# A change to a kernel

A Trainium2 kernel in Tile for eight cores. Each change is traced through the code before it is run; then its result is given, and at the end why.

## The inputs

From the reference program:

~~~python
kernel_name = 'mk_prb_d1_jaxref_r8_12fb4c'
~~~

The reference program's inputs, by name, type and shape, before any split over the cores:

~~~text
L0_attn_x: bfloat16 [32, 256, 128]
L0_attn_Wq: bfloat16 [128, 128]
L0_attn_bq: bfloat16 [128]
L0_attn_Wk: bfloat16 [128, 128]
L0_attn_bk: bfloat16 [128]
L0_attn_Wv: bfloat16 [128, 128]
L0_attn_bv: bfloat16 [128]
L0_attn_Wo: bfloat16 [128, 128]
L0_attn_norm_w: bfloat16 [8]
L0_ffn_router_w: bfloat16 [4, 128]
L0_ffn_rn_g: bfloat16 [128]
L0_ffn_rn_b: bfloat16 [128]
L0_ffn_w1: bfloat16 [4, 128, 256]
L0_ffn_ln_g: bfloat16 [4, 256]
L0_ffn_ln_b: bfloat16 [4, 256]
L0_ffn_w2: bfloat16 [4, 256, 128]
L0_ffn_on_g: bfloat16 [128]
L0_ffn_on_b: bfloat16 [128]
~~~

## The kernel

This version passes the check below. Parts that the changes do not touch are left out, as marked.

~~~python
import numpy as np
import ml_dtypes
from concourse import mybir
A = mybir.ActivationFunctionType
O = mybir.AluOpType
AX = mybir.AxisListType
F32 = mybir.dt.float32
BF = mybir.dt.bfloat16
U32 = mybir.dt.uint32
EPS = 1e-5
PARTS = [[(0, 2)], [(0, 2)], [(0, 2)], [(0, 1), (1, 2)]]
EPS_RMS = 8.0 * float(np.finfo(np.float32).eps)
SEM = {"PE": 0.2, "ACT": 0.13, "DVE": 0.13, "POOL": 0.1, "SP": 2.3, "QACT": 2.3, "QPOOL": 2.6}
START = {"POOL": 1.25, "DVE": 0.6, "ACT": 2.5, "PE": 0.4, "SP": 7.2}
BANKS = {"S": 2, "Z": 1, "G": 3}
BONUS = {}
CHOICE = {}
def input_shard_spec():
    return {"L0_attn_x": (("core_a", "core_b", "hbm"), None, None)}
class Bank:
    def __init__(self, kind):
        self.kind, self.ap, self.left, self.used = kind, None, 0, {}
class Op:
    def __init__(self, name, alts, r, w, bank, bonus, lat):
        self.name, self.alts, self.r, self.w, self.bank = name, alts, r, w, bank
        self.bonus, self.lat = bonus, lat
        self.preds, self.succs = set(), set()
class Plan:
    def __init__(self):
        self.ops = []
    def add(self, name, alts, r=(), w=(), bank=None, bonus=0.0, lat=None):
        if isinstance(alts, tuple):
            alts = [alts]
        self.ops.append(Op(name, alts, list(r), list(w), bank, bonus, lat))
    def order(self, aps):
# ... lines 36 to 59 left out
        def lat(o, eng):
            return SEM[eng] if o.lat is None else o.lat
# ... lines 62 to 68 left out
        slots = {k: [(0.0, ap) for ap in v] for k, v in aps.items()}
        waiting = {i: len(o.preds) for i, o in enumerate(ops)}
        ready = {i: 0.0 for i, n in waiting.items() if n == 0}
        done = []
        while ready:
# ... lines 74 to 81 left out
                    def at(a, t=t, o=o):
                        return max([t, free.get(a[0], 0.0)] + [v for k, v in o.bank.used.items() if k != a[0]])
                else:
                    def at(a, t=t):
                        return max(t, free.get(a[0], 0.0))
# ... lines 87 to 107 left out
            for j in sorted(o.succs):
                ready_at[j] = max(ready_at.get(j, 0.0), end + lat(o, eng))
                waiting[j] -= 1
                if waiting[j] == 0:
                    ready[j] = ready_at[j]
        assert len(done) == len(ops), [o.name for i, o in enumerate(ops) if waiting[i]]
        return sorted(done, key=lambda d: (d[0], d[1]))
def _tables():
# ... lines 116 to 142 left out
def kernel(tc, ins, outs):
    nc = tc.nc
    V, S, G, T, SP = nc.vector, nc.scalar, nc.gpsimd, nc.tensor, nc.sync
# ... lines 146 to 152 left out
    add = plan.add
    with tc.sbuf_pool(name="cst", bufs=1) as cp, tc.psum_pool(name="ps", bufs=1) as pp:
        def sb(name, shape, dt=BF):
            return cp.tile(shape, dt, name=name)
# ... lines 157 to 159 left out
        aps = {
            "S": [pp.tile([128, 1024], F32, name="sc%d" % i) for i in range(BANKS["S"])],
            "Z": [pp.tile([128, 512], F32, name="z%d" % i) for i in range(BANKS["Z"])],
            "G": [pp.tile([128, 512], F32, name="g%d" % i) for i in range(BANKS["G"])],
# ... lines 164 to 169 left out
        C = sb("C", [128, ncst])
        def c(k):
            return C[:, off[k][0] : off[k][1]]
# ... lines 173 to 178 left out
        w1, w1r = sb("w1", [128, 4, 256]), sb("w1r", [128, 4, 256])
        lng = sb("lng", [128, 1024])
        w2 = sb("w2", [128, 8, 128])
        ongb = sb("ongb", [128, 2, 128])
        rwT = sb("rwT", [128, 4])
        def load(q, key, dst, src):
            eng = {"SP": SP, "QACT": S, "QPOOL": G}[q]
            eng.dma_start(out=dst, in_=src)
        def col(k):
            return ins[k][:].unsqueeze(1)
        load("SP", "x0", x_sb[:, 0:1, :], xr[:, 0:1, :])
        load("QACT", "C1", C[:, 0:c1], ctab[:, 0:c1])
        load("SP", "Wk", wn[:, 1, :], ins["L0_attn_Wk"][:, :])
        load("QACT", "Wq", wn[:, 0, :], ins["L0_attn_Wq"][:, :])
        load("SP", "bk", cols[:, 1:2], col("L0_attn_bk"))
        load("QACT", "bq", cols[:, 0:1], col("L0_attn_bq"))
        load("SP", "nw", cols[:, 3:4], ins["L0_attn_norm_w"][:].partition_broadcast(16).unsqueeze(2))
        load("SP", "C2", C[:, c1:ncst], ctab[:, c1:ncst])
        load("SP", "x1", x_sb[:, 1:2, :], xr[:, 1:2, :])
        load("SP", "x2", x_sb[:, 2:4, :], xr[:, 2:4, :])
        load("SP", "Wv", wn[:, 2, :], ins["L0_attn_Wv"][:, :])
        load("SP", "bv", cols[:, 2:3], col("L0_attn_bv"))
        load("SP", "w1", w1[:], ins["L0_ffn_w1"].rearrange("e d h -> d e h"))
        load("SP", "w1r", w1r[:], ins["L0_ffn_w1"][:, 0, :].partition_broadcast(128))
        load("SP", "Wo", wn[:, 3, :], ins["L0_attn_Wo"][:, :])
        load("SP", "lng", lng[:], ins["L0_ffn_ln_g"].rearrange("e h -> (e h)").partition_broadcast(128))
        load("SP", "w2", w2[:].rearrange("p (e j) d -> p e (j d)", j=2), ins["L0_ffn_w2"].rearrange("e (p j) d -> p e (j d)", j=2))
        load("SP", "ongb", ongb[:, 0, :], ins["L0_ffn_on_g"][:].partition_broadcast(128))
        load("SP", "ongb", ongb[:, 1, :], ins["L0_ffn_on_b"][:].partition_broadcast(128))
        lands = {
            "x0": 2.45, "C1": 2.95, "Wk": 3.2, "Wq": 3.7, "bk": 3.8, "bq": 4.3, "nw": 4.7, "C2": 5.1, "x1": 5.4, "x2": 5.9,
            "Wv": 6.1, "bv": 6.3, "w1": 7.1, "w1r": 7.9, "Wo": 8.1, "lng": 8.9, "w2": 9.7, "ongb": 10.1,
        }
        for k, t in lands.items():
            add("load_" + k, ("IN_" + k, 0.0, lambda: None), w=[k], lat=t)
        for i, (k, dst, src) in enumerate((
            ("g", cols[:, 4:5], col("L0_ffn_rn_g")),
            ("b", cols[:, 5:6], col("L0_ffn_rn_b")),
            ("r", rwT[:], ins["L0_ffn_router_w"].rearrange("e d -> d e")),
        )):
            add("ld" + k, [
                ("POOL", 0.7, lambda dst=dst, src=src: G.dma_start(out=dst, in_=src)),
                ("SP", 0.45, lambda dst=dst, src=src: SP.dma_start(out=dst, in_=src)),
            ], w=["rwT" if k == "r" else "gb" + k], lat=2.4)
        allones, mean128 = sb("allones", [128, 128]), sb("mean128", [128, 128])
        add("ones", ("POOL", 0.15, lambda: G.memset(allones[:], 1.0)), w=["allones"])
        add("mean128", ("POOL", 0.15, lambda: G.memset(mean128[:], 1.0 / 128.0)), w=["mean128"])
        cg = sb("cg", [128, 8, 128])
        km = sb("km", [128, 4, 1024])
        for h in range(2):
            def zero(E, h=h):
                return lambda: E.memset(km[:, 2 * h : 2 * h + 2, :].rearrange("p a b -> p (a b)").bitcast(U32), 0)
            add("z_km%d" % h, [("POOL", 0.9, zero(G)), ("DVE", 1.1, zero(V))], w=["km%d_%d" % (b, g) for b in range(4) for g in (2 * h, 2 * h + 1)])
        add("z_cg", [
            ("POOL", 0.46, lambda: G.memset(cg[:].rearrange("p a b -> p (a b)").bitcast(U32), 0)),
            ("DVE", 0.56, lambda: V.memset(cg[:].rearrange("p a b -> p (a b)").bitcast(U32), 0)),
        ], w=["cgz"])
        e0f = sb("e0f", [128, 2], F32)
        add("e0", ("DVE", 0.07, lambda: V.tensor_copy(e0f[:], c("e0"))), r=["C1"], w=["e0"])
        st, mv = sb("st", [128, 8, 6], F32), sb("mv", [128, 8, 2], F32)
        mean, var = mv[:, :, 0], mv[:, :, 1]
        rstd = sb("rstd", [128, 8], F32)
        xn, xT, xnT = sb("xn", [128, 8, 128]), sb("xT", [128, 1024]), sb("xnT", [128, 1024])
        def rsqrt(dst, src):
            S.activation(dst, src, A.Ln, bias=eps_c)
            S.activation(dst, dst, A.Exp, scale=-0.5)
        def tokmajor(t):
            return t.rearrange("p (b q j) -> p b j q", j=2, q=128)
        def tok(ap, t):
            return ap[:, (t // 2) * 256 + t % 2 : (t // 2) * 256 + 256 : 2]
        def bn(b):
            def f():
                for t in (2 * b, 2 * b + 1):
                    V.bn_stats(st[:, t, :], xv[:, t, :])
                for t in (2 * b, 2 * b + 1):
                    V.bn_aggr(mv[:, t, :], st[:, t, :])
            add("bn%d" % b, ("DVE", 0.61, f), r=["x%d" % min(b, 2)], w=["mv%d" % b])
        def ln(b):
            ts = slice(2 * b, 2 * b + 2)
            if b == 0:
                bn(0)
            if b == 0:
                add("rstd0", ("ACT", 0.43, lambda: rsqrt(rstd[:, ts], var[:, ts])), r=["mv0"], w=["rstd0"])
            bk = Bank("G")
            def tr():
                pt = bk.ap[:, 0:128].bitcast(BF)
                for j in range(2):
                    T.transpose(pt[:, j * 128 : j * 128 + 128], xn[:, 2 * b + j, :], ident)
            def src():
                return bk.ap[:, 0:128].bitcast(BF).rearrange("p (j q) -> p j q", j=2)
            dst = xnT[:, b * 256 : b * 256 + 256].rearrange("p (q j) -> p j q", j=2)
            for t in (2 * b, 2 * b + 1):
                def xn_(E, t=t):
                    return lambda: E.tensor_scalar(xn[:, t, :], xv[:, t, :], mv[:, t, 0:1], rstd[:, t : t + 1], op0=O.subtract, op1=O.mult)
                add("xn%d" % t, [("DVE", 0.22, xn_(V)), ("POOL", 0.78, xn_(G))],
                    r=["rstd%d" % b], w=["xn%d" % t])
            add("xntr%d" % b, ("PE", 0.22, tr), r=["xn%d" % (2 * b), "xn%d" % (2 * b + 1), "C1"], w=["pxn%d" % b], bank=bk)
            add("xnT%d" % b, [
                ("ACT", 0.45, lambda: S.activation(dst, src(), A.Identity, bias=e0f[:, 0:1], scale=e0f[:, 1:2])),
                ("DVE", 0.45, lambda: V.tensor_scalar(dst, src(), e0f[:, 1:2], e0f[:, 0:1], op0=O.mult, op1=O.add)),
            ], r=["pxn%d" % b, "e0"], w=["xnT%d" % b], bank=bk)
        def xt_half(hf):
            bk = Bank("G")
            def tr():
                pt = bk.ap[:, 0:256].bitcast(BF)
                for t in range(4):
                    T.transpose(pt[:, t * 128 : t * 128 + 128], xv[:, 4 * hf + t, :], ident)
            add("xttr%d" % hf, ("PE", 0.44, tr), r=(["x0", "x1"] if hf == 0 else ["x2"]) + ["C1"], w=["pxt%d" % hf], bank=bk)
            dst = tokmajor(xT[:, hf * 512 : hf * 512 + 512])
            def src():
                return bk.ap[:, 0:256].bitcast(BF).rearrange("p (b j q) -> p b j q", b=2, j=2)
            add("xT%d" % hf, [("ACT", 0.48, lambda: S.copy(dst, src())), ("DVE", 0.6, lambda: V.tensor_copy(dst, src()))], r=["pxt%d" % hf], w=["xT%d" % hf], bank=bk)
        wp, wT = sb("wp", [128, 3, 128]), sb("wT", [128, 6, 128])
        nw, rtab = sb("nw", [128, 2], F32), sb("rtab", [128, 512])
        def wprep(i, k):
            def f(E):
                return lambda: E.tensor_tensor(wp[:, i, :], wn[:, i, :], wn[:, i, 0:1].to_broadcast([128, 128]), op=O.subtract)
            add("ws" + k, [("DVE", 0.2, f(V)), ("POOL", 0.42, f(G))], r=["W" + k], w=["ws" + k])
            add("wb" + k, [
                ("DVE", 0.07, lambda: V.tensor_copy(wp[:, i, 0:1], cols[:, i : i + 1])),
                ("POOL", 0.13, lambda: G.tensor_copy(wp[:, i, 0:1], cols[:, i : i + 1])),
            ], r=["ws" + k, "b" + k], w=["wb" + k])
            bk = Bank("G")
            n = 1 if k == "v" else 2
            def tr():
                pt = bk.ap[:, 0:128].bitcast(BF)
                for j in range(n):
                    T.transpose(pt[:, j * 128 : j * 128 + 128], wp[:, i, :], c("perm") if j else ident)
            add("wtr" + k, ("PE", 0.11 * n, tr), r=["wb" + k, "C1"], w=["pw" + k], bank=bk)
            dst = wT[:, 2 * i : 2 * i + n, :].rearrange("p i d -> p (i d)")
            def src():
                return bk.ap[:, 0:128].bitcast(BF)[:, 0 : n * 128]
            add("wT" + k, [
                ("DVE", 0.07 + 0.07 * n, lambda: V.tensor_copy(dst, src())),
                ("ACT", 0.06 + 0.107 * n, lambda: S.copy(dst, src())),
            ], r=["pw" + k], w=["wT" + k], bank=bk)
        def woprep():
            bk = Bank("G")
            add("wtro", ("PE", 0.11, lambda: T.transpose(bk.ap[:, 0:64].bitcast(BF), wn[:, 3, :], ident)), r=["Wo", "C1"], w=["pwo"], bank=bk)
            add("wTo", [
                ("ACT", 0.17, lambda: S.copy(wT[:, 5, :], bk.ap[:, 0:64].bitcast(BF))),
                ("DVE", 0.14, lambda: V.tensor_copy(wT[:, 5, :], bk.ap[:, 0:64].bitcast(BF))),
            ], r=["pwo"], w=["wTo"], bank=bk)
        def tables():
            bk = Bank("G")
            def f():
                T.matmul(bk.ap[:, 0:1], ident, cols[:, 3:4])
                T.matmul(bk.ap[:, 1:2], c("perm"), cols[:, 3:4])
            add("nwm", ("PE", 0.06, f), r=["nw", "C1"], w=["pnw"], bank=bk)
            add("nwc", ("DVE", 0.07, lambda: V.tensor_copy(nw[:], bk.ap[:, 0:2])), r=["pnw"], w=["nwf"], bank=bk)
            for i, k in enumerate(("cos", "sin")):
                add("rtab" + k, [
                    ("ACT", 0.4, lambda i=i, k=k: S.activation(rtab[:, i * 256 : i * 256 + 256], c(k), A.Copy, scale=nw[:, i : i + 1])),
                    ("DVE", 0.2, lambda i=i, k=k: V.tensor_scalar(rtab[:, i * 256 : i * 256 + 256], c(k), nw[:, i : i + 1], None, op0=O.mult)),
                ], r=["nwf", "C2"], w=["rtab" + k])
        qm, kT = sb("qm", [128, 4, 1024]), sb("kT", [128, 1024])
        rr, vs = sb("rr", [128, 8, 2, 16], F32), sb("vs", [128, 8, 128])
        allsq, late = {}, []
        def qkv(b):
            sl = slice(b * 256, b * 256 + 256)
            sqs = {}
            for k in "kq":
# ... lines 341 to 343 left out
                sq = sqs[k] = sb("sq%s%d" % (k, b), [128, 256])
                def mm(bk=bk, i=i):
                    for j in range(2):
                        T.matmul(bk.ap[:, j * 256 : j * 256 + 256], wT[:, 2 * i + j, :], xnT[:, sl])
                add("%sp%d" % (k, b), ("PE", 0.44 if b < 2 else 0.28, mm), r=["wT" + k, "xnT%d" % b], w=["p%s%d" % (k, b)], bank=bk)
                add("%st%d" % (k, b), ("DVE", 0.6, lambda bk=bk, t12=t12: V.tensor_tensor(t12[:], bk.ap[:], rtab[:], op=O.mult)),
                    r=["p%s%d" % (k, b), "rtabcos", "rtabsin"], w=["t%s%d" % (k, b)], bank=bk)
                add("sq%s%d" % (k, b), ("ACT", 0.27, lambda bk=bk, sq=sq: S.activation(sq[:], bk.ap[:, 0:256], A.Square)),
                    r=["p%s%d" % (k, b)], w=["sq%s%d" % (k, b)], bank=bk)
                if k == "k":
                    add("ka%d" % b, [
                        ("DVE", 0.2, lambda t12=t12: V.tensor_tensor(kT[:, sl], t12[:, 0:256], t12[:, 256:512], op=O.add)),
                        ("POOL", 0.63, lambda t12=t12: G.tensor_tensor(kT[:, sl], t12[:, 0:256], t12[:, 256:512], op=O.add)),
                    ],
                        r=["tk%d" % b], w=["kT%d" % b])
                    for g in range(4):
# ... lines 360 to 363 left out
                                ("DVE", 0.135, lambda g=g, rw=rw: V.tensor_copy(km[rw, g, sl], kT[rw, sl])),
                                ("POOL", 0.34, lambda g=g, rw=rw: G.tensor_copy(km[rw, g, sl], kT[rw, sl])),
# ... lines 366 to 370 left out
                                ("DVE", 0.135, lambda g=g, rw=rw: V.tensor_copy(km[rw, g, sl], kT[rw, sl])),
                                ("POOL", 0.34, lambda g=g, rw=rw: G.tensor_copy(km[rw, g, sl], kT[rw, sl])),
                            ]
                        add("km%d_%d" % (b, g), alts, r=["kT%d" % b], w=["km%d_%d" % (b, g)])
                else:
                    qr = sb("qr%d" % b, [128, 256])
                    add("qa%d" % b, [
                        ("DVE", 0.2, lambda t12=t12, qr=qr: V.tensor_tensor(qr[:], t12[:, 0:256], t12[:, 256:512], op=O.add)),
                        ("POOL", 0.63, lambda t12=t12, qr=qr: G.tensor_tensor(qr[:], t12[:, 0:256], t12[:, 256:512], op=O.add)),
                    ],
                        r=["tq%d" % b], w=["qr%d" % b])
                    add("qm%d" % b, ("DVE", 0.6, lambda qr=qr: V.tensor_tensor(
                        qm[:, :, sl].rearrange("p m (s i) -> p m s i", i=8),
                        qr[:].rearrange("p (s i) -> p s i", i=8).unsqueeze(1).to_broadcast([128, 4, 32, 8]),
                        c("hm").rearrange("p (m i) -> p m i", m=4).unsqueeze(2).to_broadcast([128, 4, 32, 8]),
                        op=O.mult)), r=["qr%d" % b, "C2"], w=["qm%d" % b])
            allsq.update({(k, b): sqs[k] for k in "kq"})
            bk2 = Bank("G")
            grp = [2, 3] if b == 3 else [b]
            def mmk():
                for n, bb in enumerate(grp):
                    for i, k in enumerate("qk"):
                        for t in range(2):
                            T.matmul(bk2.ap[:, n * 64 + t * 32 + i * 16 : n * 64 + t * 32 + i * 16 + 16], allsq[k, bb][:, t * 128 : t * 128 + 128], c("hones"))
            r = rr[:, 2 * b : 2 * b + 2]
            def rcp():
                g, n = (rr[:, 4:8], 4) if b == 3 else (r, 2)
                S.activation(g, bk2.ap[:, 0 : 32 * n].rearrange("p (t i h) -> p t i h", t=n, i=2), A.Ln, bias=epsr_c)
                S.activation(g, g, A.Exp, scale=-1.0)
            if b != 2:
                add("pk%d" % b, ("PE", 0.13 * len(grp), mmk), r=["sq%s%d" % (k, bb) for k in "kq" for bb in grp] + ["C2"], w=["pk%d" % b], bank=bk2)
                def rcp_dve():
                    g, n = (rr[:, 4:8], 4) if b == 3 else (r, 2)
                    V.tensor_scalar(g, bk2.ap[:, 0 : 32 * n].rearrange("p (t i h) -> p t i h", t=n, i=2), EPS_RMS, None, op0=O.add)
                    V.reciprocal(g, g)
                add("rr%d" % b, [("ACT", 0.46, rcp), ("DVE", 0.65 if b < 3 else 1.1, rcp_dve)], r=["pk%d" % b], w=["rr%d" % bb for bb in grp], bank=bk2)
            if b >= 2:
                late.append(lambda: vproj(b))
            else:
                vproj(b)
        def vproj(b):
            r = rr[:, 2 * b : 2 * b + 2]
            bk3 = Bank("G")
            def mmv():
                for t in range(2):
                    T.matmul(bk3.ap[:, t * 128 : t * 128 + 128], xnT[:, (2 * b + t) * 128 : (2 * b + t + 1) * 128], wT[:, 4, :])
            add("pv%d" % b, ("PE", 0.14, mmv), r=["xnT%d" % b, "wTv"], w=["pv%d" % b], bank=bk3)
            add("vs%d" % b, ("DVE", 0.34, lambda: V.tensor_tensor(
                vs[:, 2 * b : 2 * b + 2, :].rearrange("p t (h i) -> p t h i", h=16),
                bk3.ap[:, 0:256].rearrange("p (t h i) -> p t h i", t=2, h=16),
                r[:, :, 1, :].unsqueeze(3).to_broadcast([128, 2, 16, 8]), op=O.mult)),
                r=["pv%d" % b, "rr%d" % b], w=["vs%d" % b], bank=bk3)
        NP = 24
        causal = sb("causal", [128, 128])
        add("causal1", [("POOL", 0.15, lambda: G.memset(causal[:], 1.0)), ("DVE", 0.12, lambda: V.memset(causal[:], 1.0))], w=["causal"])
        add("causal2", ("POOL", 0.25, lambda: G.affine_select(
            causal[:], causal[:], [[1, 128]], O.is_ge, 0.0, base=0, channel_multiplier=-1)), r=["causal"], w=["causal"])
        Pt = [sb("P%d" % i, [128, 8, 128]) for i in range(NP)]
        zT = sb("zT", [128, 1024])
        npt = [0]
        def attn(b):
            zb = Bank("Z")
            Pk = {}
            def scores(kc, qc, g2):
                n = npt[0] % NP
                npt[0] += 1
                P, pkey = Pt[n], "P%d" % n
                bk = Bank("S")
                def mm():
                    for gi in range(2):
                        T.matmul(
                            bk.ap[:, gi * 512 : gi * 512 + 512].rearrange("p (m q) -> p m q", m=4),
                            km[:, 2 * g2 + gi, (2 * b + kc) * 128 : (2 * b + kc + 1) * 128],
                            qm[:, :, (2 * b + qc) * 128 : (2 * b + qc + 1) * 128],
                        )
                tag = "%d_%d%d%d" % (b, kc, qc, g2)
                add("sc" + tag, ("PE", 0.75 if b == 0 else 0.54, mm), r=["qm%d" % b] + ["km%d_%d" % (b, 2 * g2 + i) for i in range(2)], w=["s" + tag], bank=bk)
                add("sq" + tag, ("ACT", 0.905, lambda: S.activation(
                    P[:], bk.ap[:].rearrange("p (m q) -> p m q", m=8), A.Square)), r=["s" + tag], w=[pkey], bank=bk)
                if kc == qc:
                    add("mk" + tag, [
                        ("POOL", 1.03, lambda: G.affine_select(P[:], P[:], [[0, 8], [1, 128]], O.is_ge, 0.0, base=0, channel_multiplier=-1)),
                        ("DVE", 0.6, lambda: V.tensor_tensor(P[:], P[:], causal[:].unsqueeze(1).to_broadcast([128, 8, 128]), op=O.mult)),
                    ], r=[pkey, "causal"], w=[pkey])
                Pk[kc, qc, g2] = P, pkey
            def pv(qc, g2):
                def mm():
                    for hh in range(8):
                        h = 8 * g2 + hh
                        for kc in range(qc + 1):
                            T.matmul(
                                zb.ap[:, qc * 128 + 8 * h : qc * 128 + 8 * h + 8],
                                Pk[kc, qc, g2][0][:, hh, :],
                                vs[:, 2 * b + kc, 8 * h : 8 * h + 8],
                                start=kc == 0,
                                stop=kc == qc,
                            )
                add("pv%d_%d%d" % (b, qc, g2), ("PE", 0.2 * (qc + 1), mm),
                    r=["vs%d" % b] + [Pk[kc, qc, g2][1] for kc in range(qc + 1)], w=["z%d_%d%d" % (b, qc, g2)], bank=zb)
            for a in ((0, 0, 0), (0, 0, 1), (1, 1, 0), (1, 1, 1), (0, 1, 0), (0, 1, 1)):
                scores(*a)
            pv(0, 0)
            pv(0, 1)
            pv(1, 0)
            pv(1, 1)
            zs = sb("zs%d" % b, [128, 2, 128])
            def zp():
                return zb.ap[:, 256:384].bitcast(BF)
            dst = zT[:, b * 256 : b * 256 + 256]
            for n, (lo, hi) in enumerate(PARTS[b]):
                tag = "%d_%d" % (b, n)
                sc, sp = slice(lo, hi), slice(lo * 128, hi * 128)
                w = (hi - lo) / 2.0
                add("zs" + tag, ("DVE", 0.06 + 0.28 * w, lambda sc=sc, sp=sp, lo=lo, hi=hi: V.tensor_tensor(
                    zs[:, sc, :].rearrange("p t (h i) -> p t h i", h=16),
                    zb.ap[:, sp].rearrange("p (t h i) -> p t h i", t=hi - lo, h=16),
                    rr[:, 2 * b + lo : 2 * b + hi, 0, :].unsqueeze(3).to_broadcast([128, hi - lo, 16, 8]), op=O.mult)),
                    r=["z%d_%d%d" % (b, i, j) for i in range(lo, hi) for j in range(2)] + ["rr%d" % b], w=["zs" + tag], bank=zb)
                def tr(lo=lo, hi=hi):
                    for qc in range(lo, hi):
                        T.transpose(zp()[:, qc * 128 : qc * 128 + 128], zs[:, qc, :], ident)
                add("ztr" + tag, ("PE", 0.14 * w, tr), r=["zs" + tag], w=["pzt" + tag], bank=zb)
                add("zT" + tag, [
                    ("ACT", 0.06 + 0.21 * w, lambda sp=sp: S.copy(dst[:, sp], zp()[:, sp])),
                    ("DVE", 0.06 + 0.14 * w, lambda sp=sp: V.tensor_copy(dst[:, sp], zp()[:, sp])),
                ], r=["pzt" + tag], w=["zT" + tag], bank=zb)
        w1c, w1g, gm = sb("w1c", [128, 4, 256]), sb("w1g", [128, 1024]), sb("gm", [128, 4, 128])
        def w1prep():
            w1d, w1s = sb("w1d", [128, 4, 256]), sb("w1s", [128, 4], F32)
            for e in range(4):
                add("w1d%d" % e, ("DVE", 0.335, lambda e=e: V.scalar_tensor_tensor(
                    w1d[:, e, :], w1[:, e, :], 1.0, w1r[:, e, :], op0=O.mult, op1=O.subtract, accum_out=w1s[:, e : e + 1])),
                    r=["w1", "w1r"], w=["w1d%d" % e])
            add("w1m", [
                ("DVE", 0.07, lambda: V.tensor_scalar(w1s[:], w1s[:], -1.0 / 256.0, None, op0=O.mult)),
                ("POOL", 0.15, lambda: G.tensor_scalar(w1s[:], w1s[:], -1.0 / 256.0, None, op0=O.mult)),
                ("ACT", 0.1, lambda: S.mul(w1s[:], w1s[:], -1.0 / 256.0)),
            ], r=["w1d%d" % e for e in range(4)], w=["w1s"])
            for e in range(4):
                add("w1c%d" % e, [
                    ("DVE", 0.2, lambda e=e: V.tensor_scalar(w1c[:, e, :], w1d[:, e, :], w1s[:, e : e + 1], None, op0=O.add)),
                    ("ACT", 0.28, lambda e=e: S.activation(w1c[:, e, :], w1d[:, e, :], A.Identity, bias=w1s[:, e : e + 1])),
                ], r=["w1s", "w1d%d" % e], w=["w1c%d" % e])
            add("w1g", [
                ("POOL", 2.07, lambda: G.tensor_tensor(w1g[:], w1c[:].rearrange("p e h -> p (e h)"), lng[:], op=O.mult)),
                ("DVE", 0.61, lambda: V.tensor_tensor(w1g[:], w1c[:].rearrange("p e h -> p (e h)"), lng[:], op=O.mult)),
            ],
                r=["w1c%d" % e for e in range(4)] + ["lng"], w=["w1ga"])
            add("lnb", ("SP", 0.56, lambda: SP.dma_start(
                out=w1g[0:1, :], in_=ins["L0_ffn_ln_b"].rearrange("e h -> (e h)").unsqueeze(0))), r=["w1ga"], w=["w1g"])
            w1t = sb("w1t", [128, 8, 128])
            bk, bk2 = Bank("G"), Bank("G")
            def tr():
                for i in range(8):
                    T.transpose(bk.ap[:].bitcast(BF)[:, i * 128 : i * 128 + 128],
                                w1c[:].rearrange("p e (j h) -> p (e j) h", j=2)[:, i, :], ident)
            add("w1tr", ("PE", 0.86, tr), r=["w1c%d" % e for e in range(4)], w=["pw1t"], bank=bk)
            add("w1t", [
                ("ACT", 0.9, lambda: S.copy(w1t[:].rearrange("p a b -> p (a b)"), bk.ap[:].bitcast(BF))),
                ("DVE", 0.6, lambda: V.tensor_copy(w1t[:].rearrange("p a b -> p (a b)"), bk.ap[:].bitcast(BF))),
            ], r=["pw1t"], w=["w1t"], bank=bk)
            def mm():
                for e in range(4):
                    for j in range(2):
                        T.matmul(bk2.ap[:, e * 128 : e * 128 + 128], w1t[:, 2 * e + j, :], w1t[:, 2 * e + j, :], start=j == 0, stop=j == 1)
            add("gmm", ("PE", 0.86, mm), r=["w1t"], w=["pgm"], bank=bk2)
            add("gm", [
                ("ACT", 0.48, lambda: S.activation(gm[:].rearrange("p a b -> p (a b)"), bk2.ap[:], A.Copy, scale=1.0 / 256.0)),
                ("DVE", 0.6, lambda: V.tensor_scalar(gm[:].rearrange("p a b -> p (a b)"), bk2.ap[:], 1.0 / 256.0, None, op0=O.mult)),
            ],
                r=["pgm"], w=["gm"], bank=bk2)
        gw = sb("gw", [128, 8, 4], F32)
        def router():
            def dve(name, dur, f, r, w):
                add(name, ("DVE", dur, lambda: f(V)), r=r, w=w)
            def two(name, dur, pool, f, r, w):
                add(name, [("DVE", dur, lambda: f(V)), ("POOL", pool, lambda: f(G))], r=r, w=w)
            wr, colf, whl = sb("wr", [128, 4], F32), sb("colf", [128, 2], F32), sb("whl", [128, 12])
            two("colf", 0.07, 0.13, lambda E: E.tensor_copy(colf[:], cols[:, 4:6]), ["gbg", "gbb"], ["colf"])
            two("wr", 0.13, 0.2, lambda E: E.tensor_scalar(wr[:], rwT[:], colf[:, 0:1], None, op0=O.mult), ["colf", "rwT"], ["wr"])
            two("wh", 0.07, 0.13, lambda E: E.tensor_copy(whl[:, 0:4], wr[:]), ["wr"], ["wh"])
            two("wl", 0.07, 0.2, lambda E: E.tensor_tensor(whl[:, 4:8], wr[:], whl[:, 0:4], op=O.subtract), ["wr", "wh"], ["wl"])
            two("wb", 0.13, 0.2, lambda E: E.tensor_scalar(whl[:, 8:12], rwT[:], colf[:, 1:2], None, op0=O.mult), ["colf", "rwT"], ["wbb"])
            bk = Bank("G")
            def mm():
                for t in range(8):
                    T.matmul(bk.ap[:, t * 8 : t * 8 + 8], tok(xT, t), whl[:, 0:8])
                T.matmul(bk.ap[:, 64:76], allones[:], whl[:])
            add("plog", ("PE", 0.3, mm), r=["xT0", "xT1", "wh", "wl", "wbb", "allones"], w=["plog"], bank=bk)
            lg = sb("lg", [128, 76], F32)
            add("lg", [
                ("DVE", 0.14, lambda: V.tensor_copy(lg[:], bk.ap[:, 0:76])),
# ... lines 563 to 566 left out
            def bt(ap):
                return ap.unsqueeze(2).to_broadcast([128, 8, 4])
            def be(ap):
                return ap.unsqueeze(1).to_broadcast([128, 8, 4])
# ... lines 571 to 604 left out
        cdr = [nc.dram_tensor("cdr%d" % i, [8, 512], BF) for i in range(2)]
        Cb = [sb("Cb%d" % i, [128, 4, 512]) for i in range(2)]
        def var_half(hf):
# ... lines 608 to 614 left out
                add("gx%d_%d" % (hf, e), ("DVE", 0.6, lambda bk=bk, e=e: V.tensor_tensor(gx[:, e, :], bk.ap[:], xnT[:, sl], op=O.mult)),
                    r=["pg%d_%d" % (hf, e)] + xk, w=["gx%d_%d" % (hf, e)], bank=bk)
            bk2, bk3 = Bank("G"), Bank("G")
            def mm():
                for e in range(4):
                    for t in range(4):
                        T.matmul(bk2.ap[:, t * 4 + e : t * 4 + e + 1], tok(gx[:, e, :], t), c("ones"))
            v = vr[:, 4 * hf : 4 * hf + 4, :]
            add("vv%d" % hf, ("PE", 0.45, mm), r=["gx%d_%d" % (hf, e) for e in range(4)], w=["pvv%d" % hf], bank=bk2)
            add("vm%d" % hf, ("DVE", 0.08, lambda: V.tensor_scalar(
                v, bk2.ap[:, 0:16].rearrange("p (t e) -> p t e", e=4), 0.0, None, op0=O.max)), r=["pvv%d" % hf], w=["vr%d" % hf], bank=bk2)
            add("vq%d" % hf, ("ACT", 0.43, lambda: rsqrt(v, v)), r=["vr%d" % hf], w=["vr%d" % hf])
            add("cgc%d" % hf, ("DVE", 0.09, lambda: V.tensor_tensor(
                cg[:, 4 * hf : 4 * hf + 4, 0:4], v, gw[:, 4 * hf : 4 * hf + 4, :], op=O.mult)), r=["vr%d" % hf, "gw", "cgz"], w=["cgc%d" % hf])
            def tr():
                for t in range(4):
                    T.transpose(bk3.ap[:, 0:256].bitcast(BF)[:, t * 128 : t * 128 + 128], cg[:, 4 * hf + t, :], ident)
            def src():
                return bk3.ap[0:8, 0:256].bitcast(BF).rearrange("p (b j q) -> p b j q", b=2, j=2)
            add("ctr%d" % hf, ("PE", 0.28, tr), r=["cgc%d" % hf, "cgg"], w=["pct%d" % hf], bank=bk3)
# ... lines 635 to 641 left out
        m1, m2 = sb("m1", [128, 8, 128]), sb("m2", [128, 8, 128])
        so, mo, ro = sb("so", [128, 8, 6], F32), sb("mo", [128, 8, 2], F32), sb("ro", [128, 8], F32)
        def moe_half(hf):
            sl = slice(hf * 512, hf * 512 + 512)
            xk = ["xnT%d" % (2 * hf), "xnT%d" % (2 * hf + 1)]
            R = sb("R%d" % hf, [128, 8, 512])
# ... lines 648 to 650 left out
                    ("DVE", 0.335, lambda he=he, e=e: V.tensor_tensor(he[:], Cb[hf][:, e, :], xnT[:, sl], op=O.mult)),
                    ("POOL", 1.12, lambda he=he, e=e: G.tensor_tensor(he[:], Cb[hf][:, e, :], xnT[:, sl], op=O.mult)),
# ... lines 653 to 661 left out
                        ("DVE", 0.6, lambda bk=bk, i=i: V.tensor_scalar(R[:, i, :], bk.ap[:], 0.0, None, op0=O.max)),
# ... lines 663 to 665 left out
        def norm_batch(hf, b, R):
            bk = Bank("G")
            for j in range(2):
                t = 2 * b + j
                def mm(t=t, j=j):
                    for i in range(8):
                        T.matmul(bk.ap[:, j * 128 : j * 128 + 128], tok(R[:, i, :], t - 4 * hf), w2[:, i, :], start=i == 0, stop=i == 7)
                add("po%d" % t, ("PE", 0.54, mm), r=["R%d_%d" % (hf, i) for i in range(8)] + ["w2"], w=["po%d" % t], bank=bk)
            def bns():
                for j in range(2):
                    V.bn_stats(so[:, 2 * b + j, :], bk.ap[:, j * 128 : j * 128 + 128])
                for j in range(2):
                    V.bn_aggr(mo[:, 2 * b + j, :], so[:, 2 * b + j, :])
            def sub():
                for j in range(2):
                    t = 2 * b + j
                    V.scalar_tensor_tensor(m1[:, t, :], bk.ap[:, j * 128 : j * 128 + 128], mo[:, t, 0:1], ongb[:, 0, :], op0=O.subtract, op1=O.mult)
            ts = slice(2 * b, 2 * b + 2)
            add("bno%d" % b, ("DVE", 0.61, bns), r=["po%d" % (2 * b), "po%d" % (2 * b + 1)], w=["mo%d" % b], bank=bk)
            add("m1%d" % b, ("DVE", 0.52, sub), r=["mo%d" % b, "ongb"], w=["m1%d" % b], bank=bk)
            if b >= 2:
                add("ro%d" % b, ("ACT", 0.43, lambda: rsqrt(ro[:, ts], mo[:, ts, 1])), r=["mo%d" % b], w=["ro%d" % b])
            elif b == 1:
                add("ro1", ("ACT", 0.43, lambda: rsqrt(ro[:, 0:4], mo[:, 0:4, 1])), r=["mo0", "mo1"], w=["ro0", "ro1"])
        def out_batch(b, cc):
            bk = Bank("G")
            def pre():
                pa = bk.ap[:, 0:256]
                T.matmul(pa, ident, x_sb[:, b, :], start=True, stop=False)
                T.matmul(pa, ident, xn[:, 2 * b : 2 * b + 2, :].rearrange("p j d -> p (j d)"), start=False, stop=False)
                T.matmul(pa, ident, m2[:, 2 * b : 2 * b + 2, :].rearrange("p j d -> p (j d)"), start=False, stop=False)
                T.matmul(pa.rearrange("p (j d) -> p j d", j=2), mean128[:], ongb[:, 1:2, :].to_broadcast([128, 2, 128]), start=False, stop=False)
            def scale_dve():
                for t in (2 * b, 2 * b + 1):
                    V.tensor_scalar(m2[:, t, :], m1[:, t, :], ro[:, t : t + 1], None, op0=O.mult)
            def scale_act():
                for t in (2 * b, 2 * b + 1):
                    S.activation(m2[:, t, :], m1[:, t, :], A.Copy, scale=ro[:, t : t + 1])
            def scale_pool():
                G.tensor_tensor(m2[:, 2 * b : 2 * b + 2, :], m1[:, 2 * b : 2 * b + 2, :],
                                ro[:, 2 * b : 2 * b + 2].unsqueeze(2).to_broadcast([128, 2, 128]), op=O.mult)
            add("m2%d" % b, [("DVE", 0.34, scale_dve), ("POOL", 0.66, scale_pool), ("ACT", 0.38, scale_act)], r=["m1%d" % b, "ro%d" % b], w=["m2%d" % b])
            add("pre%d" % b, ("PE", 0.53, pre), r=["ongb", "mean128", "m2%d" % b, "xn%d" % (2 * b), "xn%d" % (2 * b + 1), "zs%d_0" % b], w=["pre%d" % b], bank=bk)
            for n, (lo, hi) in enumerate(PARTS[b]):
                tag = "%d_%d" % (b, n)
                pr = slice(64 * lo, 64 * hi)
                def zo(pr=pr, n=n):
                    for j in range(2):
                        T.matmul(bk.ap[pr, j * 128 : j * 128 + 128], zT[:, b * 256 + 2 * pr.start + j : b * 256 + 2 * pr.stop : 2], wT[:, 5, :],
                                 start=False, stop=j == 1)
                add("pa" + tag, ("PE", 0.15, zo), r=["zT" + tag, "wTo", "pre%d" % b], w=["pa" + tag], bank=bk)
                add("os" + tag, [
                    ("DVE", 0.33, lambda pr=pr: V.tensor_copy(osb[b][pr, :], bk.ap[pr, 0:256])),
                    ("ACT", 0.27, lambda pr=pr: S.copy(osb[b][pr, :], bk.ap[pr, 0:256])),
                ], r=["pa" + tag], w=["os" + tag], bank=bk)
                i = slots.index((b, n))
                def send(pr=pr, i=i):
                    inc = cc.remote_dma_broadcast_einops(every[i][:], osb[b][pr, :], remote_sem=cc.sems[i], repeat="R p f -> S p R f")
                    cc.wait_inc(cc.sems[i], inc, acquire=[every[i][:]])
                def store(pr=pr, i=i):
                    SP.dma_start(
                        out=out[:, 2 * pr.start : 2 * pr.stop, :].rearrange("(r b) (p j) d -> b p r (j d)", b=4, j=2)[b], in_=every[i][:])
                w = (hi - lo) / 2.0
                add("send" + tag, ("POOL", 0.06, send), r=["os" + tag], w=["sent%d" % i, "sends"], lat=0.4)
                add("bc" + tag, ("DMA", 1.46 * w, lambda: None), r=["sent%d" % i], w=["got%d" % i], lat=0.31)
                add("out" + tag, ("SP", 0.4, store), r=["got%d" % i], w=["out%d" % i], lat=0.7)
                add("od" + tag, ("DMA", 1.56 * w, lambda: None), r=["out%d" % i], w=["od%d" % i], lat=0.9)
        with tc.collective(replica_groups=[list(range(8))], shared_outs=[e[:] for e in every], sems=len(slots)) as cc:
            for b in (1, 2, 3):
                bn(b)
# ... lines 736 to 763 left out
~~~

## The check

Each version is built for the chip and then run in the instruction-level simulator with its race detector on. The run must end, and the outputs must be finite and agree with the reference within bounds. A version can fail by a data race, a semaphore race, a deadlock, NaN or inf, wrong values, a read of memory that it has not written, or a refusal by the build. The simulator fills memory that was never written with NaN and refuses most reads of bytes that still belong to an earlier tile. Tile gives a tile its slot at its first write; tiles of one tag take their slots in the order in which the code first writes them, while other ready work may be reordered; a deadlock over slots is found when the kernel is built.

## Change 1, to the kernel above

~~~diff
--- before.py
+++ after.py
@@ -206,8 +206,8 @@
         load("SP", "ongb", ongb[:, 0, :], ins["L0_ffn_on_g"][:].partition_broadcast(128))
         load("SP", "ongb", ongb[:, 1, :], ins["L0_ffn_on_b"][:].partition_broadcast(128))
         lands = {
-            "x0": 2.45, "C1": 2.95, "Wk": 3.2, "Wq": 3.7, "bk": 3.8, "bq": 4.3, "nw": 4.7, "C2": 5.1, "x1": 5.4, "x2": 5.9,
-            "Wv": 6.1, "bv": 6.3, "w1": 7.1, "w1r": 7.9, "Wo": 8.1, "lng": 8.9, "w2": 9.7, "ongb": 10.1,
+            "x0": 2.45, "C1": 2.95, "Wk": 3.2, "Wq": 3.7, "bk": 3.8, "bq": 4.3, "nw": 4.8, "C2": 5.45, "x1": 5.65, "x2": 6.15,
+            "Wv": 6.35, "bv": 6.6, "w1": 7.7, "w1r": 8.5, "Wo": 8.65, "lng": 9.4, "w2": 10.2, "ongb": 10.55,
         }
         for k, t in lands.items():
             add("load_" + k, ("IN_" + k, 0.0, lambda: None), w=[k], lat=t)
@@ -218,7 +218,7 @@
         )):
             add("ld" + k, [
                 ("POOL", 0.7, lambda dst=dst, src=src: G.dma_start(out=dst, in_=src)),
-                ("SP", 0.45, lambda dst=dst, src=src: SP.dma_start(out=dst, in_=src)),
+                ("SP", 0.9, lambda dst=dst, src=src: SP.dma_start(out=dst, in_=src)),
             ], w=["rwT" if k == "r" else "gb" + k], lat=2.4)
         allones, mean128 = sb("allones", [128, 128]), sb("mean128", [128, 128])
         add("ones", ("POOL", 0.15, lambda: G.memset(allones[:], 1.0)), w=["allones"])
@@ -272,7 +272,7 @@
                     return lambda: E.tensor_scalar(xn[:, t, :], xv[:, t, :], mv[:, t, 0:1], rstd[:, t : t + 1], op0=O.subtract, op1=O.mult)
                 add("xn%d" % t, [("DVE", 0.22, xn_(V)), ("POOL", 0.78, xn_(G))],
                     r=["rstd%d" % b], w=["xn%d" % t])
-            add("xntr%d" % b, ("PE", 0.22, tr), r=["xn%d" % (2 * b), "xn%d" % (2 * b + 1), "C1"], w=["pxn%d" % b], bank=bk)
+            add("xntr%d" % b, ("PE", 0.17, tr), r=["xn%d" % (2 * b), "xn%d" % (2 * b + 1), "C1"], w=["pxn%d" % b], bank=bk)
             add("xnT%d" % b, [
                 ("ACT", 0.45, lambda: S.activation(dst, src(), A.Identity, bias=e0f[:, 0:1], scale=e0f[:, 1:2])),
                 ("DVE", 0.45, lambda: V.tensor_scalar(dst, src(), e0f[:, 1:2], e0f[:, 0:1], op0=O.mult, op1=O.add)),
@@ -398,12 +398,12 @@
                 S.activation(g, bk2.ap[:, 0 : 32 * n].rearrange("p (t i h) -> p t i h", t=n, i=2), A.Ln, bias=epsr_c)
                 S.activation(g, g, A.Exp, scale=-1.0)
             if b != 2:
-                add("pk%d" % b, ("PE", 0.13 * len(grp), mmk), r=["sq%s%d" % (k, bb) for k in "kq" for bb in grp] + ["C2"], w=["pk%d" % b], bank=bk2)
+                add("pk%d" % b, ("PE", 0.09 * len(grp), mmk), r=["sq%s%d" % (k, bb) for k in "kq" for bb in grp] + ["C2"], w=["pk%d" % b], bank=bk2)
                 def rcp_dve():
                     g, n = (rr[:, 4:8], 4) if b == 3 else (r, 2)
                     V.tensor_scalar(g, bk2.ap[:, 0 : 32 * n].rearrange("p (t i h) -> p t i h", t=n, i=2), EPS_RMS, None, op0=O.add)
                     V.reciprocal(g, g)
-                add("rr%d" % b, [("ACT", 0.46, rcp), ("DVE", 0.65 if b < 3 else 1.1, rcp_dve)], r=["pk%d" % b], w=["rr%d" % bb for bb in grp], bank=bk2)
+                add("rr%d" % b, [("ACT", 0.5, rcp), ("DVE", 0.65 if b < 3 else 1.1, rcp_dve)], r=["pk%d" % b], w=["rr%d" % bb for bb in grp], bank=bk2)
             if b >= 2:
                 late.append(lambda: vproj(b))
             else:
@@ -420,59 +420,71 @@
                 bk3.ap[:, 0:256].rearrange("p (t h i) -> p t h i", t=2, h=16),
                 r[:, :, 1, :].unsqueeze(3).to_broadcast([128, 2, 16, 8]), op=O.mult)),
                 r=["pv%d" % b, "rr%d" % b], w=["vs%d" % b], bank=bk3)
-        NP = 24
-        causal = sb("causal", [128, 128])
-        add("causal1", [("POOL", 0.15, lambda: G.memset(causal[:], 1.0)), ("DVE", 0.12, lambda: V.memset(causal[:], 1.0))], w=["causal"])
-        add("causal2", ("POOL", 0.25, lambda: G.affine_select(
-            causal[:], causal[:], [[1, 128]], O.is_ge, 0.0, base=0, channel_multiplier=-1)), r=["causal"], w=["causal"])
-        Pt = [sb("P%d" % i, [128, 8, 128]) for i in range(NP)]
+        NP = 20
+        tri2 = sb("tri2", [128, 2, 64])
+        add("tri0", [("POOL", 0.15, lambda: G.memset(tri2[:], 1.0)), ("DVE", 0.12, lambda: V.memset(tri2[:], 1.0))], w=["tri2"])
+        def fold():
+            G.affine_select(tri2[:, 1, :], tri2[:, 1, :], [[1, 64]], O.is_ge, 0.0, base=64, channel_multiplier=-1)
+            G.affine_select(tri2[0:64, 0, :], tri2[0:64, 0, :], [[1, 64]], O.is_ge, 0.0, base=0, channel_multiplier=-1)
+            G.tensor_copy(tri2[64:128, 0, :], tri2[64:128, 1, :])
+        add("tri1", ("POOL", 0.6, fold), r=["tri2"], w=["tri2"])
+        Pt = [sb("P%d" % i, [128, 16, 64]) for i in range(NP)]
+        v2 = sb("v2", [128, 4, 128])
         zT = sb("zT", [128, 1024])
         npt = [0]
         def attn(b):
             zb = Bank("Z")
             Pk = {}
-            def scores(kc, qc, g2):
+            k0, q0 = 256 * b, 256 * b
+            def scores(tag, parts, mask):
                 n = npt[0] % NP
                 npt[0] += 1
                 P, pkey = Pt[n], "P%d" % n
                 bk = Bank("S")
                 def mm():
-                    for gi in range(2):
-                        T.matmul(
-                            bk.ap[:, gi * 512 : gi * 512 + 512].rearrange("p (m q) -> p m q", m=4),
-                            km[:, 2 * g2 + gi, (2 * b + kc) * 128 : (2 * b + kc + 1) * 128],
-                            qm[:, :, (2 * b + qc) * 128 : (2 * b + qc + 1) * 128],
-                        )
-                tag = "%d_%d%d%d" % (b, kc, qc, g2)
-                add("sc" + tag, ("PE", 0.75 if b == 0 else 0.54, mm), r=["qm%d" % b] + ["km%d_%d" % (b, 2 * g2 + i) for i in range(2)], w=["s" + tag], bank=bk)
-                add("sq" + tag, ("ACT", 0.905, lambda: S.activation(
-                    P[:], bk.ap[:].rearrange("p (m q) -> p m q", m=8), A.Square)), r=["s" + tag], w=[pkey], bank=bk)
-                if kc == qc:
-                    add("mk" + tag, [
-                        ("POOL", 1.03, lambda: G.affine_select(P[:], P[:], [[0, 8], [1, 128]], O.is_ge, 0.0, base=0, channel_multiplier=-1)),
-                        ("DVE", 0.6, lambda: V.tensor_tensor(P[:], P[:], causal[:].unsqueeze(1).to_broadcast([128, 8, 128]), op=O.mult)),
-                    ], r=[pkey, "causal"], w=[pkey])
-                Pk[kc, qc, g2] = P, pkey
-            def pv(qc, g2):
+                    for rows, klo, qlo in parts:
+                        for g in range(4):
+                            T.matmul(
+                                bk.ap[rows, g * 256 : g * 256 + 256].rearrange("p (m q) -> p m q", m=4),
+                                km[:, g, k0 + klo : k0 + klo + rows.stop - rows.start],
+                                qm[:, :, q0 + qlo : q0 + qlo + 64],
+                            )
+                name = "%d_%s" % (b, tag)
+                dur = (0.16 if b == 0 else 0.136) * 4 * len(parts) + (0.22 if len(parts) > 1 else 0)
+                add("sc" + name, ("PE", dur, mm), r=["qm%d" % b] + ["km%d_%d" % (b, g) for g in range(4)], w=["s" + name], bank=bk)
+                add("sq" + name, ("ACT", 0.905, lambda: S.activation(
+                    P[:], bk.ap[:].rearrange("p (h q) -> p h q", h=16), A.Square)), r=["s" + name], w=[pkey], bank=bk)
+                if mask is not None:
+                    alts = [("DVE", 0.6, lambda: V.tensor_tensor(P[:], P[:], tri2[:, mask : mask + 1, :].to_broadcast([128, 16, 64]), op=O.mult))]
+                    if mask == 1:
+                        alts.insert(0, ("POOL", 1.03, lambda: G.affine_select(
+                            P[64:128], P[64:128], [[0, 16], [1, 64]], O.is_ge, 0.0, base=0, channel_multiplier=-1)))
+                    add("mk" + name, alts, r=[pkey, "tri2"], w=[pkey])
+                Pk[tag] = P, pkey
+            def pv(tag, out_rows, col, terms):
                 def mm():
-                    for hh in range(8):
-                        h = 8 * g2 + hh
-                        for kc in range(qc + 1):
+                    for h in range(16):
+                        for i, (src, rows, vv, c_) in enumerate(terms):
                             T.matmul(
-                                zb.ap[:, qc * 128 + 8 * h : qc * 128 + 8 * h + 8],
-                                Pk[kc, qc, g2][0][:, hh, :],
-                                vs[:, 2 * b + kc, 8 * h : 8 * h + 8],
-                                start=kc == 0,
-                                stop=kc == qc,
+                                zb.ap[out_rows, col + 8 * h : col + 8 * h + 8],
+                                Pk[src][0][rows, h, :],
+                                vv[rows, c_, 8 * h : 8 * h + 8],
+                                start=i == 0,
+                                stop=i == len(terms) - 1,
                             )
-                add("pv%d_%d%d" % (b, qc, g2), ("PE", 0.2 * (qc + 1), mm),
-                    r=["vs%d" % b] + [Pk[kc, qc, g2][1] for kc in range(qc + 1)], w=["z%d_%d%d" % (b, qc, g2)], bank=zb)
-            for a in ((0, 0, 0), (0, 0, 1), (1, 1, 0), (1, 1, 1), (0, 1, 0), (0, 1, 1)):
-                scores(*a)
-            pv(0, 0)
-            pv(0, 1)
-            pv(1, 0)
-            pv(1, 1)
+                add("pv%d_%s" % (b, tag), ("PE", 0.5 * len(terms), mm),
+                    r=["vs%d" % b] + (["v2%d" % b] if tag == "q2" else []) + [Pk[t[0]][1] for t in terms], w=["z%d_%s" % (b, tag)], bank=zb)
+            full, lo_, hi_ = slice(0, 128), slice(0, 64), slice(64, 128)
+            add("v2%d" % b, ("SP", 0.45, lambda: SP.dma_start(out=v2[64:128, b, :], in_=vs[0:64, 2 * b + 1, :])), r=["vs%d" % b], w=["v2%d" % b])
+            scores("p", [(lo_, 0, 0), (hi_, 128, 128)], 0)
+            scores("a", [(full, 0, 64)], 1)
+            scores("b", [(full, 0, 128)], None)
+            scores("c", [(full, 0, 192)], None)
+            scores("d", [(full, 128, 192)], 1)
+            pv("q0", lo_, 0, [("p", lo_, vs, 2 * b)])
+            pv("q1", hi_, 0, [("a", full, vs, 2 * b)])
+            pv("q2", lo_, 128, [("b", full, vs, 2 * b), ("p", hi_, v2, b)])
+            pv("q3", hi_, 128, [("c", full, vs, 2 * b), ("d", full, vs, 2 * b + 1)])
             zs = sb("zs%d" % b, [128, 2, 128])
             def zp():
                 return zb.ap[:, 256:384].bitcast(BF)
@@ -485,7 +497,7 @@
                     zs[:, sc, :].rearrange("p t (h i) -> p t h i", h=16),
                     zb.ap[:, sp].rearrange("p (t h i) -> p t h i", t=hi - lo, h=16),
                     rr[:, 2 * b + lo : 2 * b + hi, 0, :].unsqueeze(3).to_broadcast([128, hi - lo, 16, 8]), op=O.mult)),
-                    r=["z%d_%d%d" % (b, i, j) for i in range(lo, hi) for j in range(2)] + ["rr%d" % b], w=["zs" + tag], bank=zb)
+                    r=["z%d_q%d" % (b, i) for i in range(2 * lo, 2 * hi)] + ["rr%d" % b], w=["zs" + tag], bank=zb)
                 def tr(lo=lo, hi=hi):
                     for qc in range(lo, hi):
                         T.transpose(zp()[:, qc * 128 : qc * 128 + 128], zs[:, qc, :], ident)
@@ -524,7 +536,7 @@
                 for i in range(8):
                     T.transpose(bk.ap[:].bitcast(BF)[:, i * 128 : i * 128 + 128],
                                 w1c[:].rearrange("p e (j h) -> p (e j) h", j=2)[:, i, :], ident)
-            add("w1tr", ("PE", 0.86, tr), r=["w1c%d" % e for e in range(4)], w=["pw1t"], bank=bk)
+            add("w1tr", ("PE", 1.0, tr), r=["w1c%d" % e for e in range(4)], w=["pw1t"], bank=bk)
             add("w1t", [
                 ("ACT", 0.9, lambda: S.copy(w1t[:].rearrange("p a b -> p (a b)"), bk.ap[:].bitcast(BF))),
                 ("DVE", 0.6, lambda: V.tensor_copy(w1t[:].rearrange("p a b -> p (a b)"), bk.ap[:].bitcast(BF))),
@@ -533,7 +545,7 @@
                 for e in range(4):
                     for j in range(2):
                         T.matmul(bk2.ap[:, e * 128 : e * 128 + 128], w1t[:, 2 * e + j, :], w1t[:, 2 * e + j, :], start=j == 0, stop=j == 1)
-            add("gmm", ("PE", 0.86, mm), r=["w1t"], w=["pgm"], bank=bk2)
+            add("gmm", ("PE", 0.55, mm), r=["w1t"], w=["pgm"], bank=bk2)
             add("gm", [
                 ("ACT", 0.48, lambda: S.activation(gm[:].rearrange("p a b -> p (a b)"), bk2.ap[:], A.Copy, scale=1.0 / 256.0)),
                 ("DVE", 0.6, lambda: V.tensor_scalar(gm[:].rearrange("p a b -> p (a b)"), bk2.ap[:], 1.0 / 256.0, None, op0=O.mult)),
@@ -704,7 +716,7 @@
             def scale_pool():
                 G.tensor_tensor(m2[:, 2 * b : 2 * b + 2, :], m1[:, 2 * b : 2 * b + 2, :],
                                 ro[:, 2 * b : 2 * b + 2].unsqueeze(2).to_broadcast([128, 2, 128]), op=O.mult)
-            add("m2%d" % b, [("DVE", 0.34, scale_dve), ("POOL", 0.66, scale_pool), ("ACT", 0.38, scale_act)], r=["m1%d" % b, "ro%d" % b], w=["m2%d" % b])
+            add("m2%d" % b, [("DVE", 0.34, scale_dve), ("POOL", 0.66, scale_pool), ("ACT", 0.5, scale_act)], r=["m1%d" % b, "ro%d" % b], w=["m2%d" % b])
             add("pre%d" % b, ("PE", 0.53, pre), r=["ongb", "mean128", "m2%d" % b, "xn%d" % (2 * b), "xn%d" % (2 * b + 1), "zs%d_0" % b], w=["pre%d" % b], bank=bk)
             for n, (lo, hi) in enumerate(PARTS[b]):
                 tag = "%d_%d" % (b, n)
~~~

### Trace

1. The hunks, in order.
- `lands`: model arrival times from "nw" onward; no instruction.
- `ld*`: model cost of the SP alternative.
- `xntr`, `pk`, `rr`: model costs.
- Attention: `NP` 24 to 20, `causal` replaced by `tri2` [128,2,64], `P` reshaped to [128,16,64], new `v2` [128,4,128] filled by an SP DMA. `scores` makes five S-bank tiles per b, `pv` four groups into the Z bank.
- `zs`: read keys become `z%d_q%d`.
- `w1tr`, `gmm`, `m2`: model costs.

2. Model numbers. These feed `order`, partly left out, which chooses engines and emission order. `ones` and the other operations keep their r/w keys, so the printed data edges are unchanged. Each alternative that could now be picked writes the same destination as before. The unseen body of `order` is not guessed at.

3. Space. `P` was 24 × 2048 B = 49152 B per partition and is now 20 × 16 × 64 × 2 = 40960 B. `causal` gave 256 B and `tri2` takes 256 B; `v2` adds 1024 B. The total falls by 7168 B. Five calls per b over four b give 20, so `npt[0] % NP` never returns to an old tile.

4. Scores geometry, b=0. `bk.ap` is [128,1024] fp32, two banks. For g=0 the columns are 0:256, for g=1 256:512, for g=3 768:1024; each is 1 KiB and none crosses the 2 KiB bank edge. The operands are `km[:, g, ...]` of 64 or 128 columns and `qm[:, :, q]` of [128,4,64], giving 256 output columns. Viewed as `h=16`, head h is g*4+m, which is the old (2*g2+gi)*4+m. For b=3, k0 = 768 and "d" uses keys 896:1024 and queries 960:1024, the ends of the tensors.

5. Does the Square of tile "p" read unwritten PSUM? The part `(lo_, 0, 0)` fills rows 0:64 over all 1024 columns with keys 0:64 and queries 0:64. The part `(hi_, 128, 128)` fills rows 64:128 with keys 128:192 and queries 128:192. Together they cover `bk.ap[:]`. The other four tags use `full`.

6. Column tiles in "p". Output at partition 64 puts the matmul at column tile 64. Do the eight default-start matmuls harm each other? None accumulates over another, and a start clears bits only, not data; the Trainium skill's PSUM page limits that clearing to the bank and the written quadrants. The same page lets different column tiles use one bank at once on disjoint partitions. All of these have K=128, so there is a single row tile. Closed.

7. Causal coverage. q0 (0:64) takes keys 0:64 with mask 0. q1 (64:128) takes keys 0:128 with mask 1. q2 (128:192) takes "b", keys 0:128, unmasked, and "p" hi, keys 128:192, with mask 0. q3 (192:256) takes "c" unmasked and "d", keys 128:256, with mask 1. No allowed key is missing.

8. Mask contents. `tri2[:, 1, :]` keeps 64 + i - p >= 0, right for "a" and "d". `tri2[0:64, 0, :]` keeps i - p >= 0. The copy gives rows 64:128 of slot 0 the value at p = 64 + p', that is i - p' >= 0, right for "p" hi. `tri0` fills the tile first and `tri1` reads its key; the copy reads bytes that the first select wrote on the same partitions, and Tile tracks that dependency. The broadcast [128,1,64] to [128,16,64] matches `P[:]`.

9. The Pool alternative selects on `P[64:128]` with base 0. If channels count from the operand's first partition, it keeps i - p' >= 0, as mask 1 does on those rows; rows 0:64 are all ones in mask 1, so leaving them alone is right. If channels counted from partition 0, 64 rows would become zero and values would be wrong. The Trainium skill does not say which. The instruction carries an access pattern and a channel multiplier, which suggests counting within the operand, but no printed line proves it. This stays a residual risk.

10. The v2 DMA. Keys 128:192 lie in `vs[0:64, 2*b+1, :]`; `P_p` holds them on rows 64:128. The DMA writes `v2[64:128, b, :]`, and q2 reads exactly `v2[hi_, b, ...]`, with `v2%d` in its read list. Is `vs` complete? The DMA lists `vs%d`, written by `vproj`. For b=2 and 3 `vproj` is in `late`; where it is called is left out, but the old `attn` also read `vs%d` from within one call, so it needed the writer earlier too. Tile puts the semaphores on the DMA and the matmul. Rows 0:64 of `v2` are never read.

11. PV operands. q0: lhsT `P[0:64,h,:]` and rhs `vs[0:64,...]`, K=64, M=64, both starting at partition 0. q2's second term: both start at 64, output at 0. q1 and q3: K=128, output at 64. Starts of 0 and 64 are legal tile positions. The column offsets 8h stay below 128 and 128 + 120 + 8 = 256, clear of the transpose area at 256.

12. Accumulation in q2 and q3. For each h the first term starts and the second adds at once, with no other matmul between them in that closure. A start at the next h clears bits over quadrants 0 and 1 only after the previous pair has finished; q3 works in quadrants 2 and 3. Finished sums keep their data.

13. Row tiles sharing the Z bank. The skill's PSUM page warns that different row tiles may not write one bank together. Within q2 the sequence is rows 0:128, then 64:128, then 0:128: each neighbour overlaps in array rows, so they are not independent tiles. q0 uses rows 0:64 only. The dangerous pairing is q2's last matmul followed directly by q0 of the same b. q2 needs "b", "p" and a DMA modelled at 2.3, while q0 needs only "p" and `vs`, and is added first. An unseen order could still reverse them, but readiness points strongly the other way. Between different b, `zs` and the copies of the single Z bank intervene.

14. Evacuation. `z%d_q%d` for `range(2*lo, 2*hi)` gives q0 to q3 for (0,2), q0 and q1 for (0,1), q2 and q3 for (1,2). Columns 0:128 hold queries 0:128 over both row halves, so `zs[:, qc, :]` keeps its meaning. Every byte read has a listed writer.

15. Slots. An S bank holds only sc and sq; the mask works on `P`. The Z bank's operations depend on S results, `vs`, `v2` and `rr`, never on another Z tile. No cycle appears.

16. Weighing. No certain fault was found. The open points are the channel base of the Pool select and the unseen order around q0 and q2. The riskiest new access is q2's read of `v2[64:128]`, closed by `(["v2%d" % b] if tag == "q2" else [])` and the matching DMA destination. The forecast is a pass.

Verdict before the run: it passes the check (chance of passing: 80 in 100).

### Result

The version failed with a data race.

~~~text
concourse.bass_interp.WorkerRaceCondition: Worker process crashed during simulation: 1 (exit code 1), 2 (exit code 1), 3 (exit code 1), 4 (exit code 1), 5 (exit code 1), 6 (exit code 1), 7 (exit code 1), 8 (exit code 1)
Worker 1 raised bass_rust.PsumBankConflict: PSUM bank conflict (core 0): PE WRITE(z0_111) and the earlier PE WRITE(z0_111) both use PSUM bank 4, partitions 0-31, and nothing orders them: the earlier instruction is PE instruction #838 and engine PE is only synchronized with PE instructions through #726. PSUM collision: two Tensor Engine matmuls from different row tiles (stationary operands at SBUF partitions 64 and 0, tiling mode 64x64) write the same PSUM bank quadrant (partitions 0-63 and 0-63) without ordering. The PE array runs different row tiles of one tiling mode concurrently; on trn2 th [cut]
Prior Instruction I-942 :  PE Matmult out=[dt.float32@z0_111_set+248:[[512, 64], [1, 8]]] in=[dt.bfloat16@v2_188_set+33016:[[512, 64], [1, 8]], dt.bfloat16@P5_173_set+66496:[[1024, 64], [1, 64]]] start_tensor_calc=False stop_tensor_calc=True tile_size=(64, 64) tile_position=(64, 0) ldweights=False  layer=timed_kernel
Current Instruction I-982 :  PE Matmult out=[dt.float32@z0_111_set:[[512, 64], [1, 8]]] in=[dt.bfloat16@vs_166_set+256:[[1024, 64], [1, 8]], dt.bfloat16@P5_173_set:[[1024, 64], [1, 64]]] start_tensor_calc=True stop_tensor_calc=True tile_size=(64, 64) tile_position=(0, 0) ldweights=False  layer=timed_kernel
Prior Instruction Traceback:
File "kernel.py", line 774, in kernel
fn()
File "kernel.py", line 468, in mm
T.matmul(
~~~

## Trying a fix

Step 13 names this pairing. I-942 is q2's last matmul for b=1 (v2_188 and P5 rows 64:128, position (64, 0), offset 248); I-982 is q0's first (vs_166, position (0, 0)). This repair leaves the Z bank a single start row, whatever the order.

~~~diff
--- before.py
+++ after.py
@@ -431,4 +431,8 @@
         Pt = [sb("P%d" % i, [128, 16, 64]) for i in range(NP)]
         v2 = sb("v2", [128, 4, 128])
+        add("v2z", [
+            ("POOL", 0.3, lambda: G.memset(v2[0:64, :, :], 0.0)),
+            ("DVE", 0.56, lambda: V.memset(v2[0:64, :, :], 0.0)),
+        ], w=["v2z"])
         zT = sb("zT", [128, 1024])
         npt = [0]
@@ -474,5 +478,5 @@
                             )
                 add("pv%d_%s" % (b, tag), ("PE", 0.5 * len(terms), mm),
-                    r=["vs%d" % b] + (["v2%d" % b] if tag == "q2" else []) + [Pk[t[0]][1] for t in terms], w=["z%d_%s" % (b, tag)], bank=zb)
+                    r=["vs%d" % b] + (["v2%d" % b, "v2z"] if tag == "q2" else []) + [Pk[t[0]][1] for t in terms], w=["z%d_%s" % (b, tag)], bank=zb)
             full, lo_, hi_ = slice(0, 128), slice(0, 64), slice(64, 128)
             add("v2%d" % b, ("SP", 0.45, lambda: SP.dma_start(out=v2[64:128, b, :], in_=vs[0:64, 2 * b + 1, :])), r=["vs%d" % b], w=["v2%d" % b])
@@ -484,5 +488,5 @@
             pv("q0", lo_, 0, [("p", lo_, vs, 2 * b)])
             pv("q1", hi_, 0, [("a", full, vs, 2 * b)])
-            pv("q2", lo_, 128, [("b", full, vs, 2 * b), ("p", hi_, v2, b)])
+            pv("q2", lo_, 128, [("b", full, vs, 2 * b), ("p", full, v2, b)])
             pv("q3", hi_, 128, [("c", full, vs, 2 * b), ("d", full, vs, 2 * b + 1)])
             zs = sb("zs%d" % b, [128, 2, 128])
~~~

With K=128 in q2's second term, every Z-bank stationary operand starts at partition 0, so either order of q0 and q2 is safe. Rows 0:64 of v2 are zero and those rows of P are finite, so they add nothing. The key v2z puts the memset before the first read, and no space is added. The remaining risks are a changed plan order and a later fault that the early stop hid, such as the channel base of the Pool select. Chance of passing: 82 in 100.

The patched version passed the check.

The run confirms that widening q2's second term to `full` over a zeroed lower half of `v2` removes the reported pair, though the patched version was not run on a chip. It cures the fault rather than adding an order: q0 keeps its 64 rows, now with no partner at row 64. It gives up q2's half-height matmuls and adds a memset. Which alternative of `v2z` ran is not shown.

## Why change 1 failed

The deciding rule, from the message and the Trainium skill's PSUM page, is that different row tiles of one tiling mode must not write one bank and quadrant without ordering. Before the change every PV matmul contracted all 128 rows, `Pk[kc, qc, g2][0][:, hh, :]`, so one row tile existed. On trn2 the page records error 1004 at four or more columns; these have eight. Whether this pair would overlap in time on a chip is not shown.

The trace in hindsight. Step 13 named this very pair and dismissed it: "readiness points strongly the other way". It treated modelled readiness as an ordering and looked only at q0 following q2 "directly". The printed `r=` lists of `add("pv%d_%s" ...)` hold no edge between q0 and q2. Tile adds nothing to queue order between two TensorE writes of one bank, and the message asks for ordering, not for distance. The slices `lo_` and `hi_` on the contracted side show the two row tiles before any run.

Step 16 then listed the open point, wrongly called q2's read of `v2[64:128]` the riskiest access, and forecast a pass. Step 4 omits g=2, columns 512:768; its bank conclusion still holds. Step 9's open point, the Pool select on `P[64:128]`, stands unchanged in the patched version, though which alternative ran is not shown.

To carry over. When a change slices matmul operands to part of the contraction rows, list every pair of different row tiles of one tiling mode that write one PSUM bank and quadrant. Put a real wait between them, give them different banks, or, as here, make their stationary operands start at the same row; program order or expected readiness does not count as a wait.
